# A change to a kernel

A Trainium2 kernel in raw Bass. Each change is traced through the code before it is run; then its result is given, and at the end why.

## The inputs

The reference program's inputs, by name, type and shape:

~~~text
x: float32 [32, 128, 256]
ctx_1024: float32 [32, 128, 256]
mask_BxS2_ik0: int32 [32, 128]
g_xattn: float32 [2]
g_ffn: float32 [2]
L0_xattn_W_Q: float32 [256, 256]
L0_xattn_b_Q: float32 [256]
L0_xattn_W_K: float32 [256, 256]
L0_xattn_b_K: float32 [256]
L0_xattn_W_V: float32 [256, 256]
L0_xattn_b_V: float32 [256]
L0_xattn_W_O: float32 [256, 256]
L0_xattn_b_O: float32 [256]
L0_ffn_router_w: float32 [256, 8]
L0_ffn_router_b: float32 [8]
L0_ffn_W1: float32 [8, 256, 1024]
L0_ffn_b1: float32 [8, 1024]
L0_ffn_W2: float32 [8, 1024, 256]
L0_ffn_b2: float32 [8, 256]
L1_xattn_Wq: float32 [256, 256]
L1_xattn_Wk: float32 [256, 256]
L1_xattn_Wv: float32 [256, 256]
L1_ffn_router_w: float32 [8, 256]
L1_ffn_w_gate: float32 [8, 512, 256]
L1_ffn_w_up: float32 [8, 512, 256]
L1_ffn_w_down: float32 [8, 256, 512]
~~~

## The kernel

This version passes the check below. Parts that the changes do not touch are left out, as marked.

~~~python
from contextlib import ExitStack
import numpy as np
import concourse.bass as bass
from concourse import mybir
F32 = mybir.dt.float32
F32R = mybir.dt.float32r
I32 = mybir.dt.int32
U32 = mybir.dt.uint32
ACT = mybir.ActivationFunctionType
ALU = mybir.AluOpType
AX = mybir.AxisListType
B, S, D, NH, DK = 32, 128, 256, 16, 16
T = B * S
E = 8
F0, F1 = 1024, 512
G = 4
NG = B // G
# ... lines 18 to 24 stand in the diff
JIT = 0.02
MAGIC = 0x5F3759DF
# ... lines 27 to 67 left out
    def up(self):
        self.n += 1
        return self.sem, 1
# ... lines 71 to 76 left out
    def wait_ge(self, sem, n):
        if n > self.been.get(sem.name, 0):
            self.eng.wait_ge(sem, n)
            self.been[sem.name] = n
class Part:
    def __init__(self, g, lo, hi):
        self.g, self.lo, self.hi, self.n, self.key = g, lo, hi, hi - lo, (g, lo)
        self.js, self.bs = slice(lo, hi), slice(g * G + lo, g * G + hi)
# ... lines 85 to 88 left out
PARTS = [Part(g, 0, G) for g in range(NG - 1)] + [Part(NG - 1, 0, G - 1), Part(NG - 1, G - 1, G)]
NU = 4 * B
FIRST, LAST = -21, 146
def grp(s, k):
    g, m = divmod(s - k + 16, 16)
    return g if m == 0 and 0 <= g < NG else None
# ... lines 95 to 97 left out
def program(nc, A):
    ctx = ExitStack()
    with ctx:
        def sb(name, shape, dt=F32):
            return ctx.enter_context(nc.sbuf_tensor(name, shape, dt))
        def mark(name, keys, step=1):
            return Mark(ctx.enter_context(nc.semaphore(name)), keys, step)
# ... lines 105 to 107 left out
        ys_d = [nc.dram_tensor(n, (2 * T, D), F32, kind="Internal").ap() for n in ("ys_scr", "ys1_scr")]
        cst = sb("cst", [128, NC_])
        X = sb("X", [128, B, D])
        KXR = sb("KXR", [128, 2 * 4096], F32R)
        PTR = sb("PTR", [128, 4096], F32R)
        VA = sb("VA", [128, 3, 2, NH, 17])
        WR = sb("WR", [128, 4, 2, 2, D], F32R)
        QR = sb("QR", [128, 2, 2, 2, 512], F32R)
        U1 = sb("U1", [128, W0N])
        U2 = sb("U2", [128, W0N])
# ... lines 118 to 124 stand in the diff
        rb = sb("rb", [128, E])
        bqk = sb("bqk", [128, 3, 2])
# ... lines 127 to 134 stand in the diff
        rsi = sb("rsi", [128, 2, 2, G], I32)
        mx = sb("mx", [128, 4, 4])
# ... lines 137 to 144 left out
        PX = sb("PX", [128, G, E])
        PM = sb("PM", [128, 2, G, E])
# ... lines 147 to 152 stand in the diff
        tlm = sb("tlm", [128, E, E])
        tge = sb("tge", [128, NT - E, E])
        tv = sb("tv", [128, 4, NT - E])
        tvi = sb("tvi", [128, 2, NT - E], I32)
        pdi = sb("pdi", [128, E], I32)
        KX = KXR[:, :].rearrange("p (r z m h k) -> p r z m h k", r=2, z=2, m=2, h=8)
        KXF = KXR[:, :].bitcast(F32).rearrange("p (r n) -> p r n", r=2)
# ... lines 160 to 167 stand in the diff
        b2s = XRf[:, 6 * D:8 * D].rearrange("p (r d) -> p r d", r=2)
        WS = XRf[:, 0:8 * D].rearrange("p (w t n) -> p w t n", w=4, t=2)
# ... lines 170 to 176 stand in the diff
        MI = U3[:, 3072:3584].bitcast(I32).rearrange("p (g k) -> p g k", g=G)
        MF = U3[:, 3584:4096].rearrange("p (g k) -> p g k", g=G)
        HB = U3[:, 0:4096].rearrange("p (r f n) -> p r f n", r=2, f=8)
        YF = [u[:, i * 2048:(i + 1) * 2048].rearrange("p (k g d) -> p k g d", k=2, g=G) for u in (U1, U2, U3) for i in range(2)]
        YL = U4[:, 0:8 * D].rearrange("p (r k d) -> p r k d", r=4, k=2)
# ... lines 182 to 188 stand in the diff
        oview = A["out"].rearrange("b s d -> s b d")
        xin = A["x"].rearrange("b s d -> s b d")
        def xr(g):
            return XR if g < NG - 1 else XR2
        LL = range(2)
        units = [(L, i) for L in LL for i in range(NU)]
# ... lines 195 to 199 left out
        tiles = [(L, i) for L in LL for i in range(NT)]
        NFs = (8, 4)
        hid = [(L, i, q) for L in LL for i in range(NT) for q in range(4)]
        hsp = [(L, i, q) for L in LL for i in range(NT) for q in ((0, 1, 2, 3), (1, 3))[L]]
        tile2 = [(L, i, a) for L in LL for i in range(NT) for a in range(2)]
        d_w = mark("d_w", range(8), 16)
        d_x = [mark(f"d_x{g}", [g], 16) for g in range(NG)]
        d_ctx = [mark(f"d_ctx{r}", [k for k in grps if k[1] % 2 == r], 16) for r in range(2)]
        d_mi = mark("d_mi", range(NG), 16)
# ... lines 209 to 215 stand in the diff
        d_pad = [mark(f"d_pad{x}", LL, 16) for x in range(E)]
        d_w2 = mark("d_w2", range(3), 16)
        d_yf = [mark(f"d_yf{r}", [(g, k) for g in range(NG) if g % 6 == r for k in range(2)], 16) for r in range(6)]
        d_out = mark("d_out", range(NG), 16)
        s_th, s_bq, s_ir, s_va = (mark(n, [0]) for n in ("s_th", "s_bq", "s_ir", "s_va"))
        s_kz = mark("s_kz", [(L, r) for L in LL for r in range(2)])
# ... lines 222 to 226 left out
        m_xt, m_q, m_k, m_v = (mark(n, gt2) for n in ("m_xt", "m_q", "m_k", "m_v"))
        m_ot, m_op = mark("m_ot", range(B)), mark("m_op", range(B))
        m_lt, m_lg, m_rk = mark("m_lt", prt2), mark("m_lg", prts), mark("m_rk", prts)
# ... lines 230 to 232 left out
        p_rs1 = mark("p_rs1", [k for k in grps if k[1]])
        p_rs2 = mark("p_rs2", [k for k in prts if k[1] < NG - 1])
# ... lines 235 to 258 stand in the diff
                fw = (F0, F1)[L] // 2
# ... lines 260 to 265 stand in the diff
                if s == 1 and L == 0:
                    out.append((("bo",), s_bov, (0,)))
                if L == 0 and (b := bat(s, 7)) is not None:
                    out.append((("ot", b), v_ot, (b,)))
                if L == 0 and (b := bat(s, 9)) is not None:
# ... lines 271 to 281 left out
        for L in LL:
# ... lines 283 to 286 left out
        def banks_out(w, L):
            w.wait_ge(*a_p[L, NU - 1])
            w.wait_ge(*a_pt[L, NU - 1])
            w.wait_ge(*v_on[L, B - 1])
            w.wait_ge(*a_v[L, NG - 1, 1])
# ... lines 292 to 299 stand in the diff
            (wh, wl), (xh, xl) = left, right
            e.matmul(o, wh, xh, start=first, stop=False)
            e.matmul(o, wh, xl, start=False, stop=False)
            return e.matmul(o, wl, xh, start=False, stop=done)
        def pe_proj(e, L, wi, src, m):
            ms = slice(m * 128, m * 128 + 128)
# ... lines 306 to 308 left out
        def pe_attention(e, w, L):
            if L == 1:
                experts_out(w, 0)
            for s in range(FIRST, LAST):
# ... lines 313 to 357 left out
                for h in range(2):
                    if (g := grp(s, 12 + 2 * h)) is not None:
                        w.wait_ge(*s_wl[L, 2])
                        w.wait_ge(*(a_v[L, g, 0] if h else v_q[L, g, 1]))
                        for j in range(2):
                            bs = slice((2 * h + j) * 128, (2 * h + j + 1) * 128)
# ... lines 364 to 421 left out
        def pe_turn_x(e, w, L, i):
            bank = XB[i % 2]
            w.wait_ge(*d_fx[i % 2][L, i])
            if i >= 2:
                w.wait_ge(*v_x[L, i - 2])
            for t in range(2):
# ... lines 428 to 462 stand in the diff
                e.activation(th[:, :], gt[:, :], ACT.Tanh).then_inc(*s_th(0))
            else:
                experts_out(w, 0)
                w.wait_ge(*d_w2[2])
            for i in range((4, 3)[L]):
                if i == 0:
                    w.wait_ge(*s_wq[L])
                e.activation(WR[:, i, 0], WS[:, i], ACT.Copy).then_inc(*s_wh(L, i))
            for s in range(FIRST, LAST):
# ... lines 472 to 534 left out
                for p in PARTS:
# ... lines 536 to 541 left out
                    for t in range(2):
                        if s == p.lt[t]:
# ... lines 544 to 547 left out
                            e.activation(LT[:, t, cs], BO_[:, cs], ACT.Copy).then_inc(*a_lt(*k, t))
# ... lines 549 to 556 left out
        def pad(e, w, L, x):
            w.wait_ge(*v_pd[L])
            v = e.value_load(pdi[0:1, x:x + 1], min_val=0, max_val=E * REG - TS)
# ... lines 560 to 617 stand in the diff
            e.tensor_scalar(v, mv[:, r, js, 1], EPS, None, ALU.add).then_inc(*v_c.up())
            w.wait_ge(*v_c.now)
            e.tensor_scalar(rsi[:, r, 0, js], v.bitcast(I32), 1, None, ALU.arith_shift_right).then_inc(*v_c.up())
            w.wait_ge(*v_c.now)
            return e.tensor_scalar(rsi[:, r, 1, js], rsi[:, r, 0, js], -1.0, float(MAGIC), ALU.mult, ALU.add)
        def rsqrt_steps(e, w, c, r, js, n):
            v, y, a, b = (rs[:, r, i, js] for i in range(4))
            for k in n:
                cur = y if k else rsi[:, r, 1, js].bitcast(F32)
                w.wait_ge(*c.now)
                e.tensor_tensor(a, cur, cur, ALU.mult).then_inc(*c.up())
# ... lines 629 to 637 left out
        def dve_rests(e, w, L, s):
            bank4 = BK[:, :].rearrange("p (b k) -> p b k", b=G)
            for m in range(2):
                if (g := grp(s, 2 * m)) is not None:
                    w.wait_ge(*a_k[L, g, m])
                    hi = KT[:, g % 2, :, 0, m].bitcast(F32)
# ... lines 644 to 652 left out
            for m in range(2):
                if (g := grp(s, 8 + 2 * m)) is not None:
                    w.wait_ge(*a_q[L, g, m])
                    hi, lo = (QR[:, g % 2, z, m].rearrange("p (b k) -> p b k", b=G) for z in range(2))
# ... lines 657 to 722 left out
        def dve_gates2(e, w, L, p):
            k, js = (L,) + p.key, p.js
            w.wait_ge(*a_gx[k])
            if L == 0:
                e.tensor_scalar(rt[:, 2, js, 0], rt[:, 1, js, 0], 1.0, None, ALU.add).then_inc(*v_c.up())
                w.wait_ge(*v_c.now)
                e.reciprocal(GA[:, 0, 0, p.bs], rt[:, 2, js, 0]).then_inc(*v_c.up())
                w.wait_ge(*v_c.now)
                e.tensor_tensor(GA[:, 0, 1, p.bs], GA[:, 0, 0, p.bs], rt[:, 1, js, 0], ALU.mult).then_inc(*v_c.up())
                return
            for z in range(2):
                f, x_ = rt[:, 2 + 3 * z, js], rt[:, 3 + 3 * z, js]
                e.tensor_tensor(x_, x_, f, ALU.mult).then_inc(*v_c.up())
                w.wait_ge(*v_c.now)
                e.tensor_reduce(rt[:, 7, js, z], x_, AX.X, ALU.add).then_inc(*v_c.up())
                w.wait_ge(*v_c.now)
                e.reciprocal(GA[:, 1, z, p.bs], rt[:, 7, js, z]).then_inc(*v_c.up())
        def dve_rank2(e, w, L, p):
# ... lines 741 to 749 stand in the diff
                w.wait_ge(*v_c.now)
                e.tensor_tensor(CR[:, b + 1], CR[:, b], BO_[:, 32 + j * E:32 + (j + 1) * E], ALU.add).then_inc(*v_c.up())
            w.wait_ge(*v_c.now)
            e.tensor_tensor(PX[:, js], BO_[:, 0:n * E].rearrange("p (g e) -> p g e", g=n), CR[:, p.bs], ALU.add).then_inc(*v_c.up())
            w.wait_ge(*v_c.now)
            e.tensor_tensor(PX[:, js], PX[:, js], cst[:, C_REG:C_REG + n * E].rearrange("p (g e) -> p g e", g=n), ALU.add).then_inc(*v_c.up())
            w.wait_ge(*v_c.now)
            for z in range(2):
                e.tensor_tensor(PM[:, z, js], MM[:, z, js], PX[:, js], ALU.mult).then_inc(*v_c.up())
            w.wait_ge(*v_c.now)
            e.tensor_reduce(PF[:, :, js], PM[:, :, js, :], AX.X, ALU.add).then_inc(*v_c.up())
# ... lines 761 to 764 left out
        def dve_attention(e, w, L):
# ... lines 766 to 779 left out
            for s in range(FIRST, LAST):
                if (b := bat(s, 6)) is not None:
# ... lines 782 to 789 left out
                    e.tensor_tensor(ON[:, b % 2].rearrange("p (h d) -> p h d", h=NH), o[:, :, 0:16],
                                    rec[:, b % 2, :, None].to_broadcast([128, NH, 16]), ALU.mult).then_inc(*v_on(L, b))
                    if L == 1:
                        w.wait_ge(*v_on[1, b])
                        e.scalar_tensor_tensor(X[:, b], ON[:, b % 2], th[:, 1:2], X[:, b], ALU.mult, ALU.add).then_inc(*v_xup(1, b))
                dve_rests(e, w, L, s - 1)
                if 0 <= s + 3 < NU:
# ... lines 797 to 800 left out
                    e.tensor_reduce(mx[:, i % 4], SB_[i % 3][:, :].rearrange("p (h k) -> p h k", h=4), AX.X, ALU.min).then_inc(*v_mx(L, i))
                if L == 1:
# ... lines 803 to 815 stand in the diff
                        w.wait_ge(*(v_yl[b] if L else d_x[g][g]))
                        e.bn_stats(st6[:, 0, j], X[:, b]).then_inc(*v_c.up())
# ... lines 818 to 821 left out
                if (g := grp(s, 2)) is not None:
                    dve_rsqrt_start(e, w, 0, slice(0, G)).then_inc(*v_st1(L, g))
                    if g == 0:
                        w.wait_ge(*v_st1[L, 0])
                        rsqrt_steps(e, w, v_c, 0, slice(0, G), (0, 1, 2)).then_inc(*v_c.up())
# ... lines 827 to 884 left out
        def dve_lists(e, w, L):
# ... lines 886 to 907 left out
            e.tensor_reduce(tv[:, 1], tge[:, :, :], AX.X, ALU.add).then_inc(*v_c.up())
            w.wait_ge(*v_c.now)
            e.tensor_tensor(tge[:, :, :], tge[:, :, :], tl[:, 0:1, :].to_broadcast([128, NT - E, E]), ALU.mult).then_inc(*v_c.up())
            w.wait_ge(*v_c.now)
            e.tensor_reduce(tv[:, 2], tge[:, :, :], AX.X, ALU.add).then_inc(*v_c.up())
            w.wait_ge(*v_c.now)
            e.tensor_tensor(tv[:, 3], tv[:, 0], tv[:, 2], ALU.subtract).then_inc(*v_c.up())
            w.wait_ge(*v_c.now)
            e.tensor_scalar(tv[:, 2], tv[:, 1], float(REG), float(TS), ALU.mult, ALU.add).then_inc(*v_c.up())
            w.wait_ge(*v_c.now)
            e.scalar_tensor_tensor(tv[:, 3], tv[:, 3], float(TS), tv[:, 2], ALU.mult, ALU.add).then_inc(*v_c.up())
            w.wait_ge(*v_c.now)
# ... lines 920 to 972 stand in the diff
            for r in range(2):
                e.memset(KXF[:, r], 0.0).then_inc(*s_kz(L, r))
            if L == 0:
                e.memset(VA[:, :, :, :, 16:17], 1.0).then_inc(*s_va(0))
            for s in range(FIRST, LAST):
# ... lines 978 to 989 stand in the diff
                        rsqrt_steps(e, w, p_c, 0, slice(0, G), (0, 1, 2)).then_inc(*p_rs1(L, g))
                if L == 1 and (g := grp(s, 5)) is not None:
# ... lines 992 to 994 left out
                    e.tensor_scalar(MF, MI, -NEG_R, NEG_R, ALU.mult, ALU.add).then_inc(*p_mf(g))
                if L == 0 and (b := bat(s, 6)) is not None:
                    w.wait_ge(*s_bov[0])
                    w.wait_ge(*v_ln1[0, b // G])
                    e.tensor_tensor(X[:, b], X[:, b], bo[:, :], ALU.add).then_inc(*p_xb(b))
                for p in PARTS:
# ... lines 1001 to 1004 left out
                    if s == p.e0 + 4:
                        w.wait_ge(*v_xr[k])
                        for z in range(2):
                            tok = cst[:, C_TOK + z * B + p.bs.start:C_TOK + z * B + p.bs.stop]
                            ins = e.tensor_scalar(xr(g)[:, z, p.js, D:D + 1].rearrange("p g o -> p (g o)"), tok, 1.0, None, ALU.mult)
                        ins.then_inc(*p_tok(*k))
# ... lines 1011 to 1050 stand in the diff
                w.wait_ge(*v_tl[L])
            else:
                w.wait_ge(*d_pad[i][L])
            if i >= 2:
                w.wait_ge(*m_x[L, i - 2])
                w.wait_ge(*v_xi[L, i - 2])
            if i == E:
                for x in range(E):
# ... lines 1059 to 1074 stand in the diff
            if L == 0:
                sp_load_x(e, 0)
                for n, (dst, src) in enumerate((
                        (WS[:, :, :, :], A["w_qkvo"]), (cst[:, :], A["consts"]), (bqk[:, :, :], A["b_qkv"]),
                        (gt[:, 0:2], A["g_xattn"].partition_broadcast(128)), (gt[:, 2:4], A["g_ffn"].partition_broadcast(128)),
                        (bo[:, :], A["L0_xattn_b_O"].partition_broadcast(128)), (rw[:, :, :, :], A["rw"]),
                        (rb[:, :], A["L0_ffn_router_b"].partition_broadcast(128)))):
                    e.dma_start(dst, src).then_inc(*d_w(n))
            else:
                w.wait_ge(*v_y[0, NT - 1, 1])
                for n, name in enumerate(("Wq", "Wk", "Wv")):
                    e.dma_start(WS[:, n], A["L1_xattn_" + name].rearrange("(t p) n -> p t n", p=128)).then_inc(*d_w2(n))
                experts_out(w, 0)
            for s in range(FIRST, LAST):
# ... lines 1089 to 1099 left out
                if L == 1:
                    for j in range(G):
                        if (g := grp(s, -5 + j)) is not None:
# ... lines 1103 to 1105 left out
                            e.dma_start(YL[:, b % 2], ys_d[0].rearrange("(k b p) d -> p b k d", k=2, p=128)[:, b]).then_inc(*d_yl[b % 2](b))
                if (b := bat(s, -8)) is not None:
# ... lines 1108 to 1112 left out
                    for h in range(8):
                        hs = slice(16 * h, 16 * h + 16)
                        e.dma_start(KX[hs, v, :, :, h, :].rearrange("p z m k -> p (z m) k").bitcast(F32),
                                    KT[hs, g % 2, j].rearrange("p z m k -> p (z m) k").bitcast(F32)).then_inc(*d_k[v](L, b, h))
# ... lines 1117 to 1123 stand in the diff
                lo = 0 if g < NG - 1 else G - 1
                w.wait_ge(*d_sc[g % 2][L, g, lo, 1, G - 1])
            w.wait_ge(*v_xup[L, B - 1])
            if L == 0:
# ... lines 1128 to 1143 stand in the diff
            w = Once(e)
            for L in LL:
# ... lines 1146 to 1149 left out
            for g in range(NG):
                if g >= 6:
                    w.wait_ge(*v_yf[g - 6])
                for k in range(2):
                    e.dma_start(YF[g % 6][:, k], ysv[:, k, g * G:(g + 1) * G]).then_inc(*d_yf[g % 6](g, k))
        @block.gpsimd
        def _(e):
            w = Once(e)
# ... lines 1158 to 1168 stand in the diff
            for L in LL:
                act_attention(e, w, L)
                act_experts(e, w, L)
            for g in range(NG):
                w.wait_ge(*v_yf[g])
                e.dma_start(oview[:, g * G:(g + 1) * G, :], X[:, g * G:(g + 1) * G, :]).then_inc(*d_out(g))
            w.wait_ge(*d_out[NG - 1])
        @block.vector
        def _(e):
            w = Once(e)
            for L in LL:
# ... lines 1180 to 1194 stand in the diff
            for L in LL:
                pe_attention(e, w, L)
# ... lines 1197 to 1232 left out
~~~

## The check

Each version is built for the chip and then run in the instruction-level simulator with its race detector on. The run must end, and the outputs must be finite and agree with the reference within bounds. A version can fail by a data race, a semaphore race, a deadlock, NaN or inf, wrong values, a read of memory that it has not written, or a refusal by the build. The simulator fills memory that was never written with NaN and refuses most reads of bytes that still belong to an earlier tile.

## Change 1, to the kernel above

~~~diff
--- before.py
+++ after.py
@@ -18,7 +18,7 @@
 TS = 256
 REG = T + TS
 NT = (2 * T - E) // TS + E
-ROW = D + 2
+ROW = D + 1
 W0N = 2 * F0 + 8 * D + 8
 W1N = 2 * 2 * F1 + 4 * D
 EPS = 1e-5
@@ -118,7 +118,7 @@
         U3 = sb("U3", [128, 4096])
         XR = sb("XR", [128, 2, G, ROW])
         OT = sb("OT", [128, 2, 2, 2, 128], F32R)
-        U4 = sb("U4", [128, 4 * ROW + 4 * D])
+        U4 = sb("U4", [128, 4 * ROW + 4 * D + 4])
         MK = sb("MK", [128, 2, G, 128], F32R)
         IR = sb("IR", [128, 128], F32R)
         rw = sb("rw", [128, 2, 2, E])
@@ -127,8 +127,8 @@
         bo = sb("bo", [128, D])
         gt = sb("gt", [128, 4])
         th = sb("th", [128, 4])
-        xi = sb("xi", [128, 2, 2], I32)
-        xg = sb("xg", [128, 2, 2])
+        xi = sb("xi", [128, 4, 2], I32)
+        b1s = sb("b1s", [128, 2, 8])
         st6 = sb("st6", [128, 2, G, 6])
         mv = sb("mv", [128, 2, G, 2])
         rs = sb("rs", [128, 2, 4, G])
@@ -147,6 +147,7 @@
         PF = sb("PF", [128, 2, G])
         PI = sb("PI", [128, 2, 2, G], I32)
         GA = sb("GA", [128, 2, 2, B])
+        GT = sb("GT", [128, 2, 2, B])
         CR = sb("CR", [128, B + 1, E])
         tl = sb("tl", [128, 4, E])
         tli = sb("tli", [128, 2, E], I32)
@@ -160,8 +161,7 @@
         XS = QR[:, 0, :, 0, :]
         WH = KXR[:, 0:4096]
         WL = KXR[:, 4096:8192]
-        HH = PTR[:, 0:2048].rearrange("p (f n) -> p f n", f=8)
-        HL = PTR[:, 2048:4096].rearrange("p (f n) -> p f n", f=8)
+        HS = [v.rearrange("p (z f n) -> p z f n", z=2, f=8) for v in (PTR[:, 0:4096], WR[:, :, :, :, :].rearrange("p w z t n -> p (w z t n)"))]
         XT = PTR[:, 0:2048].rearrange("p (z t n) -> p z t n", z=2, t=2)
         CT = PTR[:, 2048:4096].rearrange("p (z t n) -> p z t n", z=2, t=2)
         XRf = XR[:, :, :, :].rearrange("p k g d -> p (k g d)")
@@ -170,7 +170,7 @@
         KT = U1[:, 0:4096].bitcast(F32R).rearrange("p (r b z m k) -> p r b z m k", r=2, b=G, z=2, m=2)
         LT = U2[:, 0:1024].rearrange("p (t n) -> p t n", t=2)
         XN = U2[:, 1024:2048].rearrange("p (g d) -> p g d", g=G)
-        XR2 = U2[:, 2040:4104].rearrange("p (k g d) -> p k g d", k=2, g=G)
+        XR2 = U2[:, 2048:2048 + 2 * G * ROW].rearrange("p (k g d) -> p k g d", k=2, g=G)
         CX = U2[:, 2048:4096].rearrange("p (r t n) -> p r t n", r=2, t=2)
         PB = U3[:, 0:1536].rearrange("p (r h k) -> p r h k", r=3, h=4)
         PT = U3[:, 1536:3072].rearrange("p (r h k) -> p r h k", r=3, h=4)
@@ -182,7 +182,6 @@
         ON = U4[:, 4 * D:6 * D].rearrange("p (r d) -> p r d", r=2)
         xt = U4[:, 0:4 * ROW].rearrange("p (r a d) -> p r a d", r=2, a=2)
         yo = U4[:, 4 * ROW:4 * ROW + 4 * D].rearrange("p (r a d) -> p r a d", r=2, a=2)
-        WB = [U1, U2]
         PS = [ctx.enter_context(nc.psum_tensor(f"ps{i}", [128, 512], F32)) for i in range(8)]
         SB_, PTB, OB, BK, BO_, HBK, YB, XB = PS[0:3], PS[3:5], PS[5], PS[6], PS[7], PS[0:4], PS[4:6], PS[6:8]
         ident = cst[:, C_ID:C_ID + 128]
@@ -209,7 +208,8 @@
         d_k = [mark(f"d_k{r}", [(L, b, h) for L, b in bats if b % 2 == r for h in range(8)], 16) for r in range(2)]
         d_yl = [mark(f"d_yl{r}", [b for b in range(B) if b % 2 == r], 16) for r in range(2)]
         d_sc = [mark(f"d_sc{r}", [(L,) + p.key + (z, j) for L in LL for p in PARTS if p.g % 2 == r for z in range(2) for j in range(p.lo, p.hi)], 16) for r in range(2)]
-        d_fw = [mark(f"d_fw{r}", [k for k in tiles if k[1] % 2 == r], 16) for r in range(2)]
+        d_fw = [mark(f"d_fw{n}", tiles, 16) for n in range(4)]
+        d_b1 = [mark(f"d_b1{r}", [i for i in range(NT) if i % 2 == r], 16) for r in range(2)]
         d_fx = [mark(f"d_fx{r}", [k for k in tiles if k[1] % 2 == r], 16) for r in range(2)]
         d_b2 = [mark(f"d_b2{r}", [i for i in range(NT) if i % 2 == r], 16) for r in range(2)]
         d_fy = [mark(f"d_fy{r}", [k for k in tile2 if k[1] % 2 == r], 16) for r in range(2)]
@@ -235,24 +235,22 @@
         p_mf, v_mk = mark("p_mf", range(NG)), mark("v_mk", range(NG))
         v_on, v_xup = mark("v_on", bats), mark("v_xup", bats)
         p_xb, a_ot, v_ot = (mark(n, range(B)) for n in ("p_xb", "a_ot", "v_ot"))
-        p_yl, v_yl = mark("p_yl", range(G, B)), mark("v_yl", range(B))
+        v_yl = mark("v_yl", range(B))
         v_rs2, v_xr, a_xr, p_tok, v_lg, v_sel, v_ga1, a_gx, v_ga, v_pi = (
             mark(n, prts) for n in ("v_rs2", "v_xr", "a_xr", "p_tok", "v_lg", "v_sel", "v_ga1", "a_gx", "v_ga", "v_pi"))
         a_lt = mark("a_lt", prt2)
         v_pd, v_tl = mark("v_pd", LL), mark("v_tl", LL)
         m_x, a_x, v_x, v_xi = (mark(n, tiles) for n in ("m_x", "a_x", "v_x", "v_xi"))
-        m_h, a_h, v_h = mark("m_h", hid), mark("a_h", hid), mark("v_h", hsp)
+        m_h, a_h, a_hh, v_h = mark("m_h", hid), mark("a_h", hid), mark("a_hh", hsp), mark("v_h", hsp)
         v_hm = mark("v_hm", [k[1:] for k in hid if k[0] == 1])
         m_dn, v_y = mark("m_dn", tile2), mark("v_y", [k for k in tile2 if k[0] == 0])
-        a_y = mark("a_y", tile2)
-        wparts = [(L, i, n) for L in LL for i in range(NT) for n in range(4)]
-        a_w = mark("a_w", wparts)
-        v_w = mark("v_w", [k for k in wparts if k[2] in (1, 2)])
-        p_w = mark("p_w", [k for k in wparts if k[2] in (0, 3)])
-        p_yf, v_yf = mark("p_yf", range(NG)), mark("v_yf", range(NG))
+        a_y = mark("a_y", [k for k in tile2 if k[0] == 1])
+        m_y = (v_y, a_y)
+        a_w = [mark(f"a_w{n}", tiles) for n in range(4)]
+        v_w1, v_w2, p_w0, p_w3 = (mark(n, tiles) for n in ("v_w1", "v_w2", "p_w0", "p_w3"))
+        l_w = (p_w0, v_w1, v_w2, p_w3)
+        v_yf = mark("v_yf", range(NG))
         v_c, p_c = chain("v_c"), chain("p_c")
-        def w_low(L, i, n):
-            return (v_w if n in (1, 2) else p_w)[L, i, n]
         def w_cols(L, wb, n):
             nf, o2 = NFs[L], (2 * F0, 4 * F1)[L]
             if n < 2:
@@ -260,6 +258,10 @@
                 return wb[:, 0:o2].rearrange("p (q f) -> p q f", q=o2 // (2 * fw))[:, :, n * fw:(n + 1) * fw]
             half = nf * D // 2
             return wb[:, o2 + (n - 2) * half:o2 + (n - 1) * half]
+        def w_raw(L, n):
+            if n < 2:
+                return U1[:, n * 1024:(n + 1) * 1024].rearrange("p (q f) -> p q f", q=(2, 4)[L])
+            return U1[:, n * 1024:n * 1024 + NFs[L] * D // 2]
         def bank7(L):
             out = []
             for s in range(FIRST, LAST):
@@ -292,8 +294,9 @@
             w.wait_ge(*v_pi[(L,) + PARTS[-1].key])
         def experts_out(w, L):
             w.wait_ge(*m_dn[L, NT - 1, 1])
-            w.wait_ge(*a_y[L, NT - 1, 1])
+            w.wait_ge(*m_y[L][L, NT - 1, 1])
             w.wait_ge(*v_h[L, NT - 1, 3])
+            w.wait_ge(*p_w3[L, NT - 1])
             w.wait_ge(*d_fy[(NT - 1) % 2][L, NT - 1, 1])
             w.wait_ge(*d_fy[NT % 2][L, NT - 2, 1])
         def three(e, o, left, right, first, done):
@@ -428,35 +431,41 @@
                 for a in range(2):
                     ins = e.transpose(bank[:, t * 256 + a * 128:t * 256 + (a + 1) * 128], xt[:, i % 2, a, t * 128:(t + 1) * 128], ident)
             ins.then_inc(*m_x(L, i))
+        def pe_up(e, w, L, i):
+            w.wait_ge(*v_x[L, i])
+            for q in range(4):
+                w.wait_ge(*l_w[q // 2][L, i])
+                if i:
+                    w.wait_ge(*(v_hm[i - 1, q] if L else a_h[0, i - 1, q]))
+                for z in range(2):
+                    f = q if L else 2 * q + z
+                    for t in range(2):
+                        c = t * (F0, F1)[L] + f * 128 + z * L * 2 * F1
+                        ins = three(e, HBK[q][:, z * 256:z * 256 + 256], (WH[:, c:c + 128], WL[:, c:c + 128]),
+                                    (XS[:, 0, t * 256:t * 256 + 256], XS[:, 1, t * 256:t * 256 + 256]), t == 0, t == 1)
+                ins.then_inc(*m_h(L, i, q))
+        def pe_down(e, w, L, i):
+            nf, o2 = NFs[L], (2 * F0, 4 * F1)[L]
+            if i:
+                w.wait_ge(*m_y[L][L, i - 1, 1])
+            for f in range(nf):
+                w.wait_ge(*v_h[L, i, f | 1 if L else f // 2])
+                w.wait_ge(*l_w[2 + 2 * f // nf][L, i])
+                for a in range(2):
+                    hs, c = slice(a * 128, a * 128 + 128), o2 + f * D
+                    ins = three(e, YB[a][:, 0:D], (HS[i % 2][:, 0, f, hs], HS[i % 2][:, 1, f, hs]), (WH[:, c:c + D], WL[:, c:c + D]), f == 0, f == nf - 1)
+                if f % (nf // 2) == nf // 2 - 1:
+                    ins.then_inc(*m_dn(L, i, 2 * f // nf))
         def pe_experts(e, w, L):
             banks_out(w, L)
-            nf, o2 = NFs[L], (2 * F0, 4 * F1)[L]
             pe_turn_x(e, w, L, 0)
             for i in range(NT):
-                w.wait_ge(*v_x[L, i])
-                for q in range(4):
-                    w.wait_ge(*w_low(L, i, q // 2))
-                    if i:
-                        w.wait_ge(*(v_hm[i - 1, q] if L else a_h[0, i - 1, q]))
-                    for z in range(2):
-                        f = q if L else 2 * q + z
-                        for t in range(2):
-                            c = t * (F0, F1)[L] + f * 128 + z * L * 2 * F1
-                            ins = three(e, HBK[q][:, z * 256:z * 256 + 256], (WH[:, c:c + 128], WL[:, c:c + 128]),
-                                        (XS[:, 0, t * 256:t * 256 + 256], XS[:, 1, t * 256:t * 256 + 256]), t == 0, t == 1)
-                    ins.then_inc(*m_h(L, i, q))
+                pe_up(e, w, L, i)
                 if i + 1 < NT:
                     pe_turn_x(e, w, L, i + 1)
                 if i:
-                    w.wait_ge(*(v_y if L == 0 else a_y)[L, i - 1, 1])
-                for f in range(nf):
-                    w.wait_ge(*v_h[L, i, f | 1 if L else f // 2])
-                    w.wait_ge(*w_low(L, i, 2 + 2 * f // nf))
-                    for a in range(2):
-                        hs, c = slice(a * 128, a * 128 + 128), o2 + f * D
-                        ins = three(e, YB[a][:, 0:D], (HH[:, f, hs], HL[:, f, hs]), (WH[:, c:c + D], WL[:, c:c + D]), f == 0, f == nf - 1)
-                    if f % (nf // 2) == nf // 2 - 1:
-                        ins.then_inc(*m_dn(L, i, 2 * f // nf))
+                    pe_down(e, w, L, i - 1)
+            pe_down(e, w, L, NT - 1)
         def act_attention(e, w, L):
             if L == 0:
                 w.wait_ge(*d_w[7])
@@ -560,58 +569,68 @@
             e.dma_start(xs_d[L][bass.ds(v, TS), :].rearrange("(a p) d -> p a d", a=2),
                         cst[:, C_PAD:C_PAD + ROW][:, None, :].to_broadcast([128, 2, ROW])).then_inc(*d_pad[x](L))
         def act_w(e, w, L, i, n):
-            w.wait_ge(*d_fw[i % 2][L, i])
-            e.activation(w_cols(L, WH, n), w_cols(L, WB[i % 2], n), ACT.Copy).then_inc(*a_w(L, i, n))
+            w.wait_ge(*d_fw[n][L, i])
+            if i:
+                w.wait_ge(*(m_h[L, i - 1, 2 * n + 1] if n < 2 else m_dn[L, i - 1, n - 2]))
+            e.activation(w_cols(L, WH, n), w_raw(L, n), ACT.Copy).then_inc(*a_w[n](L, i))
         def act_turn_x(e, w, L, i):
             w.wait_ge(*m_x[L, i])
             if i:
                 w.wait_ge(*m_h[L, i - 1, 3])
             e.activation(XS[:, 0], XB[i % 2][:, :], ACT.Copy).then_inc(*a_x(L, i))
+        def act_y(e, w, i):
+            w.wait_ge(*m_dn[1, i, 1])
+            if i >= 2:
+                w.wait_ge(*d_fy[i % 2][1, i - 2, 1])
+            for a in range(2):
+                e.activation(yo[:, i % 2, a], YB[a][:, 0:D], ACT.Copy).then_inc(*a_y(1, i, a))
+        def act_hidden(e, w, L, i, q):
+            r = i % 2
+            w.wait_ge(*m_h[L, i, q])
+            if i >= 2:
+                w.wait_ge(*v_h[L, i - 2, q | 1 if L else q])
+            if L == 0:
+                w.wait_ge(*d_b1[r][i])
+                for z in range(2):
+                    f = 2 * q + z
+                    ins = e.activation(HB[:, r, f], HBK[q][:, z * 256:z * 256 + 256], ACT.Relu, bias=b1s[:, r, f:f + 1])
+                ins.then_inc(*a_h(0, i, q))
+            else:
+                e.activation(HB[:, r, q], HBK[q][:, 0:256], ACT.Silu).then_inc(*a_h(1, i, q))
+        def act_hidden_high(e, w, L, i, q):
+            r, f = i % 2, (2 * q, q - 1)[L]
+            w.wait_ge(*(v_hm[i, q] if L else a_h[0, i, q]))
+            if i >= 2:
+                w.wait_ge(*m_dn[L, i - 2, 1])
+            e.activation(HS[r][:, 0, f:f + 2], HB[:, r, f:f + 2], ACT.Copy).then_inc(*a_hh(L, i, q))
         def act_experts(e, w, L):
-            nf = NFs[L]
             for x in range(1, 4):
                 pad(e, w, L, x)
             w.wait_ge(*m_s[L, NU - 1])
-            for n in range(4):
-                act_w(e, w, L, 0, n)
+            act_w(e, w, L, 0, 0)
+            act_w(e, w, L, 0, 1)
             w.wait_ge(*m_t[L, NU - 1])
             w.wait_ge(*m_av[L, NU - 1])
             act_turn_x(e, w, L, 0)
             for i in range(NT):
-                r = i % 2
+                if L == 1 and i >= 2:
+                    act_y(e, w, i - 2)
                 if i:
-                    for n in (2, 3):
-                        w.wait_ge(*m_dn[L, i - 1, n - 2])
-                        act_w(e, w, L, i, n)
+                    act_w(e, w, L, i - 1, 3)
                 for q in range(4):
-                    w.wait_ge(*m_h[L, i, q])
-                    if i >= 2:
-                        w.wait_ge(*v_h[L, i - 2, 3])
-                    if L == 0:
-                        b1 = WB[r][:, 2 * F0 + 8 * D:2 * F0 + 8 * D + 8]
-                        for z in range(2):
-                            f = 2 * q + z
-                            ins = e.activation(HB[:, r, f], HBK[q][:, z * 256:z * 256 + 256], ACT.Relu, bias=b1[:, f:f + 1])
-                    else:
-                        ins = e.activation(HB[:, r, q], HBK[q][:, 0:256], ACT.Silu)
-                    ins.then_inc(*a_h(L, i, q))
+                    act_hidden(e, w, L, i, q)
                     if q == 1 and i + 1 < NT:
-                        w.wait_ge(*m_h[L, i, 1])
                         act_w(e, w, L, i + 1, 0)
+                    if L == 0 or q % 2:
+                        act_hidden_high(e, w, L, i, q)
                 if i + 1 < NT:
                     act_turn_x(e, w, L, i + 1)
                     act_w(e, w, L, i + 1, 1)
-                w.wait_ge(*v_xi[L, i])
-                for a in range(2):
-                    if i >= 2 and a == 0 and L == 1:
-                        w.wait_ge(*d_fy[r][L, i - 2, 1])
-                    if L == 0:
-                        w.wait_ge(*v_y[0, i, a])
-                        ins = e.activation(yo[:, r, a], yo[:, r, a], ACT.Copy, scale=xg[:, r, a:a + 1])
-                    else:
-                        w.wait_ge(*m_dn[L, i, 1])
-                        ins = e.activation(yo[:, r, a], YB[a][:, 0:D], ACT.Copy, scale=xg[:, r, a:a + 1])
-                    ins.then_inc(*a_y(L, i, a))
+                act_w(e, w, L, i, 2)
+            act_w(e, w, L, NT - 1, 3)
+            if L == 1:
+                act_y(e, w, NT - 2)
+                act_y(e, w, NT - 1)
         def dve_rsqrt_start(e, w, r, js):
             v = rs[:, r, 0, js]
             w.wait_ge(*v_c.now)
@@ -741,9 +760,7 @@
             k, js, n = (L,) + p.key, p.js, p.n
             w.wait_ge(*v_c.now)
             w.wait_ge(*s_th[0])
-            for z in range(2):
-                ins = e.tensor_scalar(xr(p.g)[:, z, js, D + 1:D + 2].rearrange("p g o -> p (g o)"), GA[:, L, z, p.bs], th[:, 2 + L:3 + L], None, ALU.mult)
-            ins.then_inc(*v_ga(*k))
+            e.tensor_scalar(GT[:, L, :, p.bs], GA[:, L, :, p.bs], th[:, 2 + L:3 + L], None, ALU.mult).then_inc(*v_ga(*k))
             w.wait_ge(*m_rk[k])
             for j in range(n):
                 b = p.bs.start + j
@@ -803,13 +820,10 @@
                     for j in range(G):
                         if (g := grp(s, -3 + j)) is not None:
                             b = g * G + j
-                            if b < G:
-                                w.wait_ge(*d_yl[b % 2][b])
-                                e.tensor_tensor(YL[:, b % 2, 0], YL[:, b % 2, 0], YL[:, b % 2, 1], ALU.add).then_inc(*v_c.up())
-                                w.wait_ge(*v_c.now)
-                            else:
-                                w.wait_ge(*p_yl[b])
-                            e.tensor_tensor(X[:, b], X[:, b], YL[:, b % 2, 0], ALU.add).then_inc(*v_yl(b))
+                            w.wait_ge(*d_yl[b % 2][b])
+                            e.scalar_tensor_tensor(X[:, b], YL[:, b % 2, 0], GT[:, 0, 0, b:b + 1], X[:, b], ALU.mult, ALU.add).then_inc(*v_c.up())
+                            w.wait_ge(*v_c.now)
+                            e.scalar_tensor_tensor(X[:, b], YL[:, b % 2, 1], GT[:, 0, 1, b:b + 1], X[:, b], ALU.mult, ALU.add).then_inc(*v_yl(b))
                 for j in range(G):
                     if (g := grp(s, -2 + j)) is not None:
                         b = g * G + j
@@ -920,53 +934,48 @@
             e.tensor_copy(tvi[:, 0], tv[:, 1]).then_inc(*v_c.up())
             e.tensor_copy(tvi[:, 1], tv[:, 3]).then_inc(*v_tl(L))
         def low_w(e, w, L, i, n):
-            w.wait_ge(*a_w[L, i, n])
+            w.wait_ge(*a_w[n][L, i])
             hi = w_cols(L, WH, n).bitcast(F32)
-            e.tensor_tensor(w_cols(L, WL, n), w_cols(L, WB[i % 2], n), hi, ALU.subtract).then_inc(*(v_w if n in (1, 2) else p_w)(L, i, n))
+            e.tensor_tensor(w_cols(L, WL, n), w_raw(L, n), hi, ALU.subtract).then_inc(*l_w[n](L, i))
         def dve_turn_x(e, w, L, i):
+            w.wait_ge(*a_x[L, i])
+            e.tensor_tensor(XS[:, 1], XB[i % 2][:, :], XS[:, 0].bitcast(F32), ALU.subtract).then_inc(*v_x(L, i))
+            if i >= 4:
+                w.wait_ge(*d_fy[i % 2][L, i - 4, 1])
+            e.tensor_copy(xi[:, i % 4], xt[:, i % 2, :, D]).then_inc(*v_xi(L, i))
+        def dve_y(e, w, i):
+            w.wait_ge(*m_dn[0, i, 1])
+            w.wait_ge(*d_b2[i % 2][i])
+            if i >= 2:
+                w.wait_ge(*d_fy[i % 2][0, i - 2, 1])
+            for a in range(2):
+                e.tensor_tensor(yo[:, i % 2, a], YB[a][:, 0:D], b2s[:, i % 2], ALU.add).then_inc(*v_y(0, i, a))
+        def dve_hidden(e, w, L, i, q):
             r = i % 2
-            w.wait_ge(*a_x[L, i])
-            e.tensor_tensor(XS[:, 1], XB[r][:, :], XS[:, 0].bitcast(F32), ALU.subtract).then_inc(*v_x(L, i))
-            if i >= 2:
-                w.wait_ge(*d_fy[r][L, i - 2, 1])
-                w.wait_ge(*a_y[L, i - 2, 1])
-            e.tensor_copy(xi[:, r], xt[:, r, :, D])
-            e.tensor_copy(xg[:, r], xt[:, r, :, D + 1]).then_inc(*v_xi(L, i))
+            if L == 1:
+                w.wait_ge(*a_h[1, i, q])
+                e.tensor_tensor(HB[:, r, q], HB[:, r, q], HBK[q][:, 256:512], ALU.mult).then_inc(*v_hm(i, q))
+                if q % 2 == 0:
+                    return
+            f = (2 * q, q - 1)[L]
+            w.wait_ge(*a_hh[L, i, q])
+            e.tensor_tensor(HS[r][:, 1, f:f + 2], HB[:, r, f:f + 2], HS[r][:, 0, f:f + 2].bitcast(F32), ALU.subtract).then_inc(*v_h(L, i, q))
         def dve_experts(e, w, L):
             dve_lists(e, w, L)
-            for n in (1, 2):
-                low_w(e, w, L, 0, n)
+            low_w(e, w, L, 0, 1)
             dve_turn_x(e, w, L, 0)
             for i in range(NT):
-                r = i % 2
-                if i:
-                    low_w(e, w, L, i, 2)
+                if L == 0 and i >= 2:
+                    dve_y(e, w, i - 2)
                 for q in range(4):
-                    if L == 1:
-                        w.wait_ge(*a_h[1, i, q])
-                        e.tensor_tensor(HB[:, r, q], HB[:, r, q], HBK[q][:, 256:512], ALU.mult).then_inc(*v_hm(i, q))
-                        if q % 2 == 0:
-                            continue
-                        w.wait_ge(*v_hm[i, q])
-                        f = q - 1
-                    else:
-                        w.wait_ge(*a_h[0, i, q])
-                        f = 2 * q
-                    if i:
-                        w.wait_ge(*m_dn[L, i - 1, 1])
-                    e.tensor_copy(HH[:, f:f + 2], HB[:, r, f:f + 2]).then_inc(*v_c.up())
-                    w.wait_ge(*v_c.now)
-                    e.tensor_tensor(HL[:, f:f + 2], HB[:, r, f:f + 2], HH[:, f:f + 2].bitcast(F32), ALU.subtract).then_inc(*v_h(L, i, q))
+                    dve_hidden(e, w, L, i, q)
                 if i + 1 < NT:
                     dve_turn_x(e, w, L, i + 1)
                     low_w(e, w, L, i + 1, 1)
-                if L == 0:
-                    w.wait_ge(*m_dn[0, i, 1])
-                    w.wait_ge(*d_b2[r][i])
-                    if i >= 2:
-                        w.wait_ge(*d_fy[r][0, i - 2, 1])
-                    for a in range(2):
-                        e.tensor_tensor(yo[:, r, a], YB[a][:, 0:D], b2s[:, r], ALU.add).then_inc(*v_y(0, i, a))
+                low_w(e, w, L, i, 2)
+            if L == 0:
+                dve_y(e, w, NT - 2)
+                dve_y(e, w, NT - 1)
         def pool_attention(e, w, L):
             if L == 1:
                 experts_out(w, 0)
@@ -978,12 +987,6 @@
                 if (g := grp(s, -2)) is not None:
                     w.wait_ge(*a_ct[L, g])
                     e.tensor_tensor(CT[:, 1], CX[:, g % 2], CT[:, 0].bitcast(F32), ALU.subtract).then_inc(*p_ct(L, g))
-                if L == 1:
-                    for j in range(G):
-                        if (g := grp(s, -3 + j)) is not None and g:
-                            b = g * G + j
-                            w.wait_ge(*d_yl[b % 2][b])
-                            e.tensor_tensor(YL[:, b % 2, 0], YL[:, b % 2, 0], YL[:, b % 2, 1], ALU.add).then_inc(*p_yl(b))
                 if (g := grp(s, 2)) is not None:
                     if g:
                         w.wait_ge(*v_st1[L, g])
@@ -1011,40 +1014,43 @@
                     for n, (z, j) in enumerate((z, j) for z in range(2) for j in range(p.lo, p.hi)):
                         if s == p.e1 + p.d[2] + n // 2:
                             w.wait_ge(*v_pi[k])
-                            w.wait_ge(*v_ga[k])
                             w.wait_ge(*a_xr[k])
                             w.wait_ge(*p_tok[k])
                             e.indirect_dma_start(xs_d[L], bass.IndirectOffsetOnAxis(ap=PI[:, g % 2, z, j:j + 1], axis=0),
                                                  xr(g)[:, z, j, :], None).then_inc(*d_sc[g % 2](L, g, p.lo, z, j))
+        def pool_y(e, w, L, i):
+            r = i % 2
+            w.wait_ge(*v_xi[L, i])
+            for a in range(2):
+                w.wait_ge(*m_y[L][L, i, a])
+                e.indirect_dma_start(ys_d[L], bass.IndirectOffsetOnAxis(ap=xi[:, i % 4, a:a + 1], axis=0), yo[:, r, a, :], None,
+                                     bounds_check=2 * T - 1, oob_is_err=False).then_inc(*d_fy[r](L, i, a))
         def pool_experts(e, w, L):
-            for n in (0, 3):
-                low_w(e, w, L, 0, n)
+            low_w(e, w, L, 0, 0)
             for i in range(NT):
-                r = i % 2
                 if i:
-                    low_w(e, w, L, i, 3)
+                    low_w(e, w, L, i - 1, 3)
+                if i >= 2:
+                    pool_y(e, w, L, i - 2)
                 if i + 1 < NT:
                     low_w(e, w, L, i + 1, 0)
-                w.wait_ge(*v_xi[L, i])
-                for a in range(2):
-                    w.wait_ge(*a_y[L, i, a])
-                    if a:
-                        w.wait_ge(*d_fy[r][L, i, 0])
-                    elif i:
-                        w.wait_ge(*d_fy[1 - r][L, i - 1, 1])
-                    e.indirect_dma_start(ys_d[L], bass.IndirectOffsetOnAxis(ap=xi[:, r, a:a + 1], axis=0), yo[:, r, a, :], None,
-                                         bounds_check=2 * T - 1, oob_is_err=False).then_inc(*d_fy[r](L, i, a))
-        def sp_fetch(e, w, L, i):
-            r = i % 2
-            if i >= E:
-                w.wait_ge(*v_tl[L])
+            low_w(e, w, L, NT - 1, 3)
+            for i in (NT - 2, NT - 1):
+                pool_y(e, w, L, i)
+        def sp_expert(e, w, L, i):
+            if i < E:
+                return i
+            w.wait_ge(*v_tl[L])
+            return e.value_load(tvi[0:1, 0, i - E:i - E + 1], min_val=0, max_val=E - 1)
+        def sp_fetch(e, w, L, i, n, v):
+            if i:
+                w.wait_ge(*l_w[n][L, i - 1])
+            src = A[("wpack0", "wpack1")[L]][bass.ds(v, 1)].rearrange("e p n -> p (e n)")
+            e.dma_start(w_raw(L, n), w_cols(L, src, n)).then_inc(*d_fw[n](L, i))
+        def sp_fetch_b1(e, w, i, v):
             if i >= 2:
-                w.wait_ge(*v_w[L, i - 2, 2])
-                w.wait_ge(*p_w[L, i - 2, 3])
-                if L == 0:
-                    w.wait_ge(*a_h[0, i - 2, 3])
-            v = i if i < E else e.value_load(tvi[0:1, 0, i - E:i - E + 1], min_val=0, max_val=E - 1)
-            e.dma_start(WB[r][:, 0:(W0N, W1N)[L]], A[("wpack0", "wpack1")[L]][bass.ds(v, 1)].rearrange("e p n -> p (e n)")).then_inc(*d_fw[r](L, i))
+                w.wait_ge(*a_h[0, i - 2, 3])
+            e.dma_start(b1s[:, i % 2], A["wpack0"][bass.ds(v, 1)].rearrange("e p n -> p (e n)")[:, 2 * F0 + 8 * D:W0N]).then_inc(*d_b1[i % 2](i))
         def sp_fetch_x(e, w, L, i):
             r = i % 2
             if i >= E:
@@ -1059,16 +1065,10 @@
                     w.wait_ge(*d_pad[x][L])
             v = i * REG if i < E else e.value_load(tvi[0:1, 1, i - E:i - E + 1], min_val=0, max_val=E * REG - TS)
             e.dma_start(xt[:, r], xs_d[L][bass.ds(v, TS), :].rearrange("(a p) d -> p a d", a=2)).then_inc(*d_fx[r](L, i))
-        def sp_fetch_b2(e, w, L, i):
-            if L:
-                return
-            r = i % 2
-            if i >= E:
-                w.wait_ge(*v_tl[L])
+        def sp_fetch_b2(e, w, i, v):
             if i >= 2:
                 w.wait_ge(*v_y[0, i - 2, 1])
-            v = i if i < E else e.value_load(tvi[0:1, 0, i - E:i - E + 1], min_val=0, max_val=E - 1)
-            e.dma_start(b2s[:, r], A["L0_ffn_b2"][bass.ds(v, 1)].rearrange("e n -> (e n)").partition_broadcast(128)).then_inc(*d_b2[r](i))
+            e.dma_start(b2s[:, i % 2], A["L0_ffn_b2"][bass.ds(v, 1)].rearrange("e n -> (e n)").partition_broadcast(128)).then_inc(*d_b2[i % 2](i))
         def sp_load_x(e, g):
             e.dma_start(X[:, g * G:(g + 1) * G, :], xin[:, g * G:(g + 1) * G, :]).then_inc(*d_x[g](g))
         def sp_attention(e, w, L):
@@ -1117,7 +1117,8 @@
                 if s == 121:
                     for b in (B - 2, B - 1):
                         w.wait_ge(*d_k[b % 2][L, b, 7])
-                    sp_fetch(e, w, L, 0)
+                    for n in range(4):
+                        sp_fetch(e, w, L, 0, n, 0)
         def sp_experts(e, w, L):
             pad(e, w, L, 0)
             for g in (NG - 2, NG - 1):
@@ -1128,16 +1129,29 @@
                 w.wait_ge(*m_ot[B - 1])
             for i in range(2):
                 sp_fetch_x(e, w, L, i)
-                sp_fetch_b2(e, w, L, i)
-            w.wait_ge(*m_xt[L, NG - 1, 1])
-            w.wait_ge(*m_lg[(L,) + PARTS[-1].key])
-            sp_fetch(e, w, L, 1)
+            if L == 0:
+                sp_fetch_b1(e, w, 0, 0)
+            for n in range(2):
+                sp_fetch(e, w, L, 1, n, 1)
             for x in range(4, E):
                 pad(e, w, L, x)
-            for i in range(2, NT):
-                sp_fetch(e, w, L, i)
-                sp_fetch_x(e, w, L, i)
-                sp_fetch_b2(e, w, L, i)
+            for i in range(NT):
+                if i + 2 < NT:
+                    sp_fetch_x(e, w, L, i + 2)
+                if i + 1 < NT:
+                    v = sp_expert(e, w, L, i + 1)
+                    if L == 0:
+                        sp_fetch_b1(e, w, i + 1, v)
+                if L == 0:
+                    sp_fetch_b2(e, w, i, sp_expert(e, w, L, i))
+                if i:
+                    sp_fetch(e, w, L, i, 3, sp_expert(e, w, L, i))
+                if i + 2 < NT:
+                    v = sp_expert(e, w, L, i + 2)
+                    for n in range(2):
+                        sp_fetch(e, w, L, i + 2, n, v)
+                if i + 1 < NT:
+                    sp_fetch(e, w, L, i + 1, 2, sp_expert(e, w, L, i + 1))
         block = ctx.enter_context(nc.Block())
         @block.sync
         def _(e):
@@ -1158,11 +1172,6 @@
             for L in LL:
                 pool_attention(e, w, L)
                 pool_experts(e, w, L)
-            for g in range(NG):
-                w.wait_ge(*d_yf[g % 6][g, 1])
-                for j in range(G - 1):
-                    ins = e.tensor_tensor(YF[g % 6][:, 0, j], YF[g % 6][:, 0, j], YF[g % 6][:, 1, j], ALU.add)
-                ins.then_inc(*p_yf(g))
         @block.scalar
         def _(e):
             w = Once(e)
@@ -1180,15 +1189,15 @@
                 dve_attention(e, w, L)
                 dve_experts(e, w, L)
             for g in range(NG):
-                y = YF[g % 6]
-                w.wait_ge(*d_yf[g % 6][g, 1])
-                e.tensor_tensor(y[:, 0, G - 1], y[:, 0, G - 1], y[:, 1, G - 1], ALU.add).then_inc(*v_c.up())
-                w.wait_ge(*p_yf[g])
-                for j in range(G):
-                    if j == G - 1:
+                for k in range(2):
+                    w.wait_ge(*d_yf[g % 6][g, 1])
+                    if k:
                         w.wait_ge(*v_c.now)
-                    ins = e.tensor_tensor(X[:, g * G + j], X[:, g * G + j], y[:, 0, j], ALU.add)
-                ins.then_inc(*v_yf(g))
+                    for j in range(G):
+                        b = g * G + j
+                        ins = e.scalar_tensor_tensor(X[:, b], YF[g % 6][:, k, j], GT[:, 1, k, b:b + 1], X[:, b], ALU.mult, ALU.add)
+                        if j == G - 1:
+                            ins.then_inc(*(v_yf(g) if k else v_c.up()))
         @block.tensor
         def _(e):
             w = Once(e)
~~~

### Trace

1. Hunks in order.
- `ROW` 258→257: XR, xt, yo, pad row.
- U4's size expression gains `+ 4`; `xi` 4 slots; `xg` out; `b1s`, `GT` new.
- HH/HL become `HS[0]`=PTR, `HS[1]`=WR.
- XR2 moves to U2 2048; `WB` out.
- `d_fw` per part n, `d_b1`, `a_hh`, `a_w[n]`, `l_w[n]`, `m_y`; `p_yl`, `p_yf` out.
- `w_raw`: four staging parts in U1.
- `experts_out`: `m_y`, `p_w3`.
- PE: down lags up by one tile.
- ACT: `act_w` waits, `act_y`, `act_hidden(_high)`.
- DVE: gate into GT, gated adds into X, `dve_y`, `dve_hidden`.
- Pool: YL add out, `v_ga` wait out, `pool_y` without `d_fy` waits.
- SP: per-part fetches, new order.
- Tail: Pool add out, gated DVE adds.

2. Shapes. NT = 8184//256+8 = 39. XR has 2056 words, WS needs 2048. U4 = 1028+1024+4 = 2056, YL needs 2048, yo ends at 2052. XR2 ends at 4104 = W0N. L0, n<2: `w_cols` [2,512] and `w_raw` [2,512]; L1: [4,256] on both. n≥2: 1024 and 512 words. WR holds 4·2·2·256 = 4096 = 2·8·256. SBUF growth is under 1 KiB. All views fit.

3. U1 and WH/WL. Can a fetch overwrite a part still being read? `sp_fetch` waits `l_w[n][L, i - 1]`, which follows `a_w[n]`, so both readers are done and one DMA is in flight per `d_fw[n]`. `act_w` waits `m_h[L, i - 1, 2 * n + 1]`: L0 part 0 is f 0..3, q 0,1; L1 part 0 is f=q 0,1. Parts 2 and 3 wait `m_dn[i-1, n-2]`. The WL write follows `a_w`. Each reuse has its wait.

4. HS and HB. `act_hidden` overwrites HB slot r after `v_h[L, i - 2, ...]`, which follows `a_hh`. `act_hidden_high` overwrites HS[r] after `m_dn[L, i - 2, 1]`. The first write to WR (i=1) follows `m_h[L,1,q]`. The Trainium skill (PSUM page) states that matmuls complete in program order, so the attention reads of WR are over. The L1 rewrite of WR comes after `experts_out`. `pe_down` waits `v_h`, covering both halves; for L1, `v_hm[i,1]` comes after `v_hm[i,0]` on the FIFO vector queue.

5. PSUM. YB is read after `m_dn[L, i, 1]`, and the next `pe_down` waits `m_y[L][L, i - 1, 1]`. HBK[q] in L1 is read by ACT, then by DVE after `a_h`, and PE rewrites it after `v_hm[i - 1, q]`. No bank has two engines at once.

6. Deadlock? PE runs turn0, up0, turn1, up1, turn2, down0, up2.
- SP trip 0: x(2) needs `v_xi[0]`; fetch(2,0) needs `p_w0[1]` (Pool trip 0); (2,1) needs `v_w1[1]`; (1,2) needs `v_w2[0]` (end of DVE trip 0).
- ACT trip 1: w(0,3), w(2,0), turn_x(2), w(2,1), then w(1,2) needs `m_dn[0,0]`; down0 needs only `v_h[0]`, `v_w2[0]`, `p_w3[0]`.
- Trip 20: SP b2(20) needs `v_y[18,1]` from the start of DVE trip 20. fetch(20,3) needs `p_w3[19]`, whose DMA went out in SP trip 19. `dve_turn_x(21)` needs `d_fy[17,1]` from Pool trip 19.
- Last: w(38,3) is fetched in SP trip 38; down38 needs `m_y[37,1]`, issued after the loops.
Every wait points to an earlier trip, and marks are raised in key order.

7. b1s, b2s, xi, yo. `sp_fetch_b1` waits `a_h[0, i - 2, 3]` and is read after `d_b1[r][i]`; b1(0) goes out before the loop, b1(1..38) inside it. xi slot i%4 is rewritten after `d_fy[..][L, i - 4, 1]`. yo slot r is rewritten after `d_fy[..][i - 2, 1]`.

8. `d_fy` counts. Both halves a=0,1 now fly on one semaphore, but every wait is for a=1, the full 32. Tile i+2 on the same semaphore needs `m_y[i+2]`, which itself waited `d_fy[i,1]`. The count cannot be filled by a later tile, so no semaphore race arises here.

9. GT. It is written for each part in `dve_rank2`, followed on DVE by `v_c` waits, and read only by DVE later. (y+b2)·gate is now formed at gather time with k matching z. The two read-modify-writes of X[:, b] are separated by `w.wait_ge(*v_c.now)`, both in attention and in the tail. The dropped `v_ga` wait guarded column D+1, which no longer exists. SP's reuse waits for YL and YF stand in omitted lines.

10. Removed scatter ordering. The old Pool loop had `w.wait_ge(*d_fy[r][L, i, 0])` and `w.wait_ge(*d_fy[1 - r][L, i - 1, 1])`. `pool_y(i)` now waits only `v_xi[i]` and `m_y[i,a]`, and `m_y[i]` waited `d_fy[i-2,1]`. Nothing ties scatter i to scatter i−1. The last two are issued back to back by `for i in (NT - 2, NT - 1)`. The Trainium skill (DMA page) says two DMAs on the same queue are not ordered; only the completion semaphore orders them. So tiles i−1 and i write `ys_d[L]` unordered.

11. Do neighbouring tiles hit the same rows of `ys_d`? Halves a=0 and a=1 hold distinct rows of one tile, and pad rows are presumably dropped by `bounds_check=2 * T - 1`. The list always has NT−E = 31 extra tiles. An expert with n rows needs (n−1)//256 extra tiles, and the sum reaches 31 only at the extreme. With uneven counts summing to 8192 about half a tile per expert is lost, giving about 28, so a few trailing tiles are spare.

12. What does a spare tile fetch? The printed offset is `tv[:, 3]*TS + tv[:, 1]*REG + TS`, with REG = 17·256, so it is tile-aligned. `pad` writes only TS rows from `pdi`. The aligned tile after an expert's last one is fully written only when n is a multiple of 256. A spare tile that stays on written rows, as the passing version must, therefore repeats a real tile and scatters the same token rows again. The lines that form `tv[:, 0]` are left out, so it is not printed which tile is repeated. If the spare tiles repeat the last real tile or one fixed tile, neighbours such as 37 and 38 write identical `ys_d[0]` rows, and the removed waits were their only order.

13. Weighing. Steps 2 to 9 close on printed lines, apart from SP's reuse wait for YL (step 9). The main open item is the write-after-write on `ys_d` between scatters of adjacent tiles. The missing order is certain (step 10); the overlap of rows is inferred from the tile count and offset arithmetic (steps 11, 12). The repeated values are equal, so outputs would not change and only the race detector would object. The forecast is a data race on DRAM, first met near the end of the layer-0 expert phase. A pass remains possible if spare tiles carry only out-of-range indices.

Verdict before the run: it fails with a data race (chance of passing: 36 in 100).

### Result

The version failed with a data race.

~~~text
RaceCondition: Single-core race (core 0)
WRITE(ys_scr) without proper synchronization with prior op WRITE(ys_scr) that updates d_fy1 to 560, but this WRITE only waited on d_fy1 >= 544. Both are SDMA packets (numbered per (queue, engine) ring, over the whole run, in the order their producers registered them): prior is packet #134 on SWDGE queue 0 (qPoolDynamic) engine 0; current is packet #136 on SWDGE queue 0 (qPoolDynamic) engine 0: same ring (engine 0), but no packet from #134 up to (not including) #136 carries DMB or WB, and a bit on the later packet itself orders nothing before it. Remedy: DMB or WB on the earlier packet (or one  [cut]
Prior Instruction I-7943 :  PL DMACopy out=[dt.float32@ys_scr_set:[[256, 8192], [1, 256]]] in=[dt.float32@U4_set+1540:[[2056, 128], [1, 256]], dt.int32@xi_set+6:[[8, 128], [1, 1]], R[Pool_val_8191_7941]] queue=qPoolDynamic mode=Copy oob_is_err=False cce_op=AluOpType.bypass single_packet=False ant_dge_precooked=False  update:S[d_fy1]+=16
Current Instruction I-7956 :  PL DMACopy out=[dt.float32@ys_scr_set:[[256, 8192], [1, 256]]] in=[dt.float32@U4_set+1028:[[2056, 128], [1, 256]], dt.int32@xi_set:[[8, 128], [1, 1]], R[Pool_val_8191_7954]] queue=qPoolDynamic mode=Copy oob_is_err=False cce_op=AluOpType.bypass single_packet=False ant_dge_precooked=False  update:S[d_fy0]+=16
~~~

## Trying a fix

Steps 10 to 12 found it. Prior `d_fy1` 560 is tile 35, half 0; current, on `d_fy0`, is tile 36, half 0, having waited only for 544, tile 33's end. `pool_y` needs the previous tile's full count. The Remedy text is cut.

~~~diff
--- before.py
+++ after.py
@@ -1022,4 +1022,6 @@
             r = i % 2
             w.wait_ge(*v_xi[L, i])
+            if i:
+                w.wait_ge(*d_fy[1 - r][L, i - 1, 1])
             for a in range(2):
                 w.wait_ge(*m_y[L][L, i, a])
~~~

The full count covers both halves of tile i-1, so each tile's scatters follow all earlier tiles in both layers, including the last two. Halves of one tile name distinct rows and may overlap in time. The added wait needs only a scatter already issued, so it closes no cycle, and it adds no increment or space. The remaining risk is a fault in layer 1 or the tail, which the run had not reached. Chance of passing: 85 in 100.

The patched version passed the check.

The pass confirms that the missing order between neighbouring tiles' scatters was the fault; the patched version was not run on a chip. The patch cures it and gives up the overlap of tile i's scatters with tile i-1's, while the two halves of a tile may still fly together. That these halves "name distinct rows" rests on left-out lines and is likely, not printed. No other printed place needs the same mend.

## Why change 1 failed

The Trainium skill, "DMA: Bandwidth & Descriptors", gives the rule: one queue does not order the writes of two DMAs; the first one's full completion count, awaited before the second is issued, does. Before the change, `w.wait_ge(*d_fy[1 - r][L, i - 1, 1])` in `pool_experts` protected the scatters of neighbouring tiles. Harm on a chip is unclear, since repeated tiles would likely write equal bytes.

The trace in hindsight. The forecast was right. Step 10 decided it: it listed the removed `d_fy` waits and found nothing tying scatter i to scatter i−1.

Step 9 is wrong that the reuse wait for YF is left out: `w.wait_ge(*v_yf[g - 6])` is printed. Step 6 overstates in "Every wait points to an earlier trip": SP trip 20 waits `v_y[0, 18, 1]`, which DVE raises in its own trip 20. Its conclusion, no deadlock, is borne out by the patched version.

Step 12 rested on the left-out lines for `tv[:, 0]`; its pair "37 and 38" was an example, and the reported pair is 35 and 36. Step 11's dropped pad rows were a guess. The result rules out the pass that step 13 left open; the message does not show that tiles 35 and 36 are spare tiles.

To carry over. When a change drops completion waits between indirect scatters into one DRAM tensor, check whether any two scatters left without an awaited completion between them can carry the same destination index, for example through repeated filler tiles. Sharing the Pool queue does not order their writes.
